# A change to a kernel

A Trainium2 kernel in Tile for eight cores. Each change is traced through the code before it is run; then its result is given, and at the end why.

## The reference

~~~python
import numpy as np
import jax
import jax.numpy as jnp
def _softmax(x, axis=-1):
    return jax.nn.softmax(x, axis=axis)
def _gelu(x):
    return jax.nn.gelu(x, approximate=True)
def _silu(x):
    return jax.nn.silu(x)
def _sigmoid(x):
    return jax.nn.sigmoid(x)
def _layernorm(x, axis=-1, eps=1e-05):
    m = jnp.mean(x, axis=axis, keepdims=True)
    v = jnp.var(x, axis=axis, keepdims=True)
    return (x - m) / jnp.sqrt(v + eps)
def _scatter_add(tgt, idx, src, axis=0):
    return tgt.at[idx].add(src)
def _segment_sum(src, seg, n):
    return jax.ops.segment_sum(src, seg, n)
kernel_name = 'mk_macaron_d1_jaxref_r4_12f82f'
def setup_float32(seed: int=0):
    np.random.seed(seed)
    _w = jnp.asarray
    def _L0_attn_setup():
        import jax, jax.numpy as jnp
        import numpy as np
        import math
        B, T, E, H = (4, 512, 256, 16)
        D = E // H
        rng = jax.random.key(0)
        k1, k2, k3, k4, k5 = jax.random.split(rng, 5)
        scale_w = 1.0 / math.sqrt(E)
        return {'query': jax.random.normal(k1, (B, T, E), jnp.float32), 'key': jax.random.normal(k2, (B, T, E), jnp.float32), 'value': jax.random.normal(k3, (B, T, E), jnp.float32), 'in_proj_weight': jax.random.normal(k4, (3 * E, E), jnp.float32) * scale_w, 'out_proj_weight': jax.random.normal(k5, (E, E), jnp.float32) * scale_w}
    _L0_attn_in = _L0_attn_setup()
    def _L0_ffn_setup():
        import jax, jax.numpy as jnp
        import numpy as np
        E = 8
        K = 2
        D = 256
        B, N = (4, 1024)
        DC = 128
        key = jax.random.key(0)
        ks = jax.random.split(key, 6)
        x = jax.random.normal(ks[0], (B, N, D), jnp.float32)
        cond = jax.random.normal(ks[1], (B, N, DC), jnp.float32)
        mask = jnp.ones((B, N), jnp.float32)
        W_shared = jax.random.normal(ks[2], (D, D), jnp.float32) * 0.02
        W_expert = jax.random.normal(ks[3], (D, D), jnp.float32) * 0.02
        W_gate = jax.random.normal(ks[4], (D, E - 1), jnp.float32) * 0.02
        bias = jnp.zeros((D,), jnp.float32)
        return dict(x=x, cond=cond, mask=mask, W_shared=W_shared, W_expert=W_expert, W_gate=W_gate, bias=bias)
    _L0_ffn_in = _L0_ffn_setup()
    _d = {'L0_attn_query': _L0_attn_in['query'], 'L0_attn_key': _L0_attn_in['key'], 'L0_attn_value': _L0_attn_in['value'], 'L0_attn_in_proj_weight': _L0_attn_in['in_proj_weight'], 'L0_attn_out_proj_weight': _L0_attn_in['out_proj_weight'], 'L0_ffn_cond': _L0_ffn_in['cond'], 'L0_ffn_mask': _L0_ffn_in['mask'], 'L0_ffn_W_shared': _L0_ffn_in['W_shared'], 'L0_ffn_W_expert': _L0_ffn_in['W_expert'], 'L0_ffn_W_gate': _L0_ffn_in['W_gate'], 'L0_ffn_bias': _L0_ffn_in['bias']}
    _x0 = _d['L0_attn_query']
    _d['L0_attn_query'] = jax.random.normal(jax.random.fold_in(jax.random.key(0), 1), (8, 1024, 256), dtype=_x0.dtype)
    del _x0
    return _d
def reference_float32(L0_attn_query, L0_attn_key, L0_attn_value, L0_attn_in_proj_weight, L0_attn_out_proj_weight, L0_ffn_cond, L0_ffn_mask, L0_ffn_W_shared, L0_ffn_W_expert, L0_ffn_W_gate, L0_ffn_bias):
    def _L0_attn_ref(query, key, value, in_proj_weight, out_proj_weight):
        import jax, jax.numpy as jnp
        import numpy as np
        import math
        B, T, E, H = (4, 512, 256, 16)
        D = E // H
        b, t, e = query.shape
        qkv = jnp.einsum('bte,fe->btf', query, in_proj_weight).reshape(b, t, 3, H, D)
        q = jnp.transpose(qkv[:, :, 0], (0, 2, 1, 3))
        k = jnp.transpose(qkv[:, :, 1], (0, 2, 1, 3))
        v = jnp.transpose(qkv[:, :, 2], (0, 2, 1, 3))
        q = q / math.sqrt(D)
        scores = jnp.einsum('bhqd,bhkd->bhqk', q, k)
        pos = jnp.arange(t)
        causal = pos[:, None] >= pos[None, :]
        scores = jnp.where(causal[None, None], scores, jnp.float32(-jnp.inf))
        attn = jax.nn.softmax(scores, axis=-1)
        out = jnp.einsum('bhqk,bhkd->bhqd', attn, v)
        out = jnp.transpose(out, (0, 2, 1, 3)).reshape(b, t, e)
        out = jnp.einsum('bte,fe->btf', out, out_proj_weight)
        return out
    def _L0_ffn_ref(x, cond, mask, W_shared, W_expert, W_gate, bias):
        import jax, jax.numpy as jnp
        import numpy as np
        E = 8
        K = 2
        D = 256
        B, N = (4, 1024)
        DC = 128
        b, n, d = x.shape
        T = b * n
        xf = x.reshape(T, d)
        scores = jax.nn.softmax(xf @ W_gate, axis=-1)
        expert_weights, _ = jax.lax.top_k(scores, K)
        expert_weights = expert_weights / expert_weights.sum(-1, keepdims=True)
        expert_indices = (jnp.arange(T * K) % E).reshape(T, K)
        te = expert_indices.reshape(-1)
        w = expert_weights.reshape(-1)
        capacity = K * T // E
        order = jnp.argsort(te, stable=True)
        sorted_e = te[order]
        hist = jnp.bincount(te, length=E)
        starts = jnp.concatenate([jnp.zeros((1,), hist.dtype), jnp.cumsum(hist)[:-1]])
        pos = jnp.arange(T * K) - starts[sorted_e]
        valid = pos < capacity
        dest = jnp.where(valid, sorted_e * capacity + pos, E * capacity)
        tok = order // K
        gathered = jnp.zeros((E * capacity + 1, d), x.dtype).at[dest].set(xf[tok])
        gathered = gathered[:-1]
        y = gathered @ W_expert.T
        contrib = w[order][:, None] * y[jnp.minimum(dest, E * capacity - 1)]
        moe_out = jnp.zeros((T, d), x.dtype).at[tok].add(jnp.where(valid[:, None], contrib, 0.0))
        shared = xf @ W_shared.T
        out = (shared + moe_out + bias).reshape(b, n, d)
        return out
    x = L0_attn_query
    x = x + 0.5 * _L0_ffn_ref(_layernorm(x, axis=-1), L0_ffn_cond, L0_ffn_mask, L0_ffn_W_shared, L0_ffn_W_expert, L0_ffn_W_gate, L0_ffn_bias)
    x = x + _L0_attn_ref(_layernorm(x, axis=-1), L0_attn_key, L0_attn_value, L0_attn_in_proj_weight, L0_attn_out_proj_weight)
    x = x + 0.5 * _L0_ffn_ref(_layernorm(x, axis=-1), L0_ffn_cond, L0_ffn_mask, L0_ffn_W_shared, L0_ffn_W_expert, L0_ffn_W_gate, L0_ffn_bias)
    return x
_drawn_inputs = setup_float32
def setup_float32(seed=0):
    import zlib
    import numpy as np
    out = dict(_drawn_inputs(seed))
    spreads = {'L0_ffn_bias': (0.0, 0.1)}
    factors = {}
    for name, (base, spread) in spreads.items():
        noise = np.random.default_rng([zlib.crc32(name.encode()), seed]).standard_normal(out[name].shape)
        drawn = base * np.exp(spread * noise) if base else spread * noise
        out[name] = jnp.asarray(drawn.astype(out[name].dtype))
    for name, factor in factors.items():
        out[name] = (out[name] * factor).astype(out[name].dtype)
    return out
def setup_inputs():
    return {k: jnp.asarray(v).astype(jnp.bfloat16) for k, v in setup_float32(0).items()}
def reference(**inputs):
    out = reference_float32(**{k: v.astype(jnp.float32) for k, v in inputs.items()})
    return jax.tree.map(lambda v: v.astype(jnp.bfloat16), out)
~~~

## The kernel

This version passes the check below.

~~~python
from concourse import mybir
import concourse.bass as bass
F32 = mybir.dt.float32
BF = mybir.dt.bfloat16
I32 = mybir.dt.int32
U16 = mybir.dt.uint16
ALU = mybir.AluOpType
ACTF = mybir.ActivationFunctionType
AX = mybir.AxisListType
LIMIT = 64.0
EPS = 1e-5
NT = 8
H = 16
VW = 17
def input_shard_spec():
    return {"L0_attn_query": (("core_a", "core_b", "hbm"), None, None)}
def kernel(tc, ins, outs):
    nc = tc.nc
    x_in = ins["L0_attn_query"]
    out = outs[0]
    with (
        tc.sbuf_pool(name="const", bufs=1) as cp,
        tc.sbuf_pool(name="work", bufs=3) as wp,
        tc.sbuf_pool(name="probs", bufs=4) as pp,
        tc.psum_pool(name="ps_s", bufs=2) as ps_s,
        tc.psum_pool(name="ps_o", bufs=2) as ps_o,
        tc.psum_pool(name="ps_m", bufs=2) as ps_m,
    ):
        x_sb = cp.tile([128, NT, 256], BF, name="x_sb")
        xv = x_in[0].rearrange("(t p) e -> p t e", p=128)
        wse = cp.tile([128, 2, 2, 256], BF, name="wse")
        win = cp.tile([128, 6, 256], BF, name="win")
        wout = cp.tile([128, 2, 256], BF, name="wout")
        nc.sync.dma_start(out=x_sb[:, 0:1, :], in_=xv[:, 0:1, :])
        nc.scalar.dma_start(out=wse[:, 0], in_=ins["L0_ffn_W_shared"].rearrange("(c p) e -> p c e", p=128))
        nc.sync.dma_start(out=wse[:, 1], in_=ins["L0_ffn_W_expert"].rearrange("(c p) e -> p c e", p=128))
        nc.scalar.dma_start(out=win[:], in_=ins["L0_attn_in_proj_weight"].rearrange("(c p) e -> p c e", p=128))
        nc.sync.dma_start(out=x_sb[:, 1:4, :], in_=xv[:, 1:4, :])
        nc.sync.dma_start(out=x_sb[:, 4:8, :], in_=xv[:, 4:8, :])
        nc.scalar.dma_start(out=wout[:], in_=ins["L0_attn_out_proj_weight"].rearrange("(c p) e -> p c e", p=128))
        brow = cp.tile([128, 256], BF, name="brow")
        nc.vector.memset(brow[:], 0.0)
        nc.sync.dma_start(out=brow[0:1, :], in_=ins["L0_ffn_bias"].rearrange("(o e) -> o e", o=1))
        ident = cp.tile([128, 128], BF, name="ident")
        nc.gpsimd.memset(ident[:], 1.0)
        nc.gpsimd.affine_select(out=ident[:], in_=ident[:], pattern=[[-1, 128]], compare_op=ALU.is_equal,
                                fill=0.0, base=0, channel_multiplier=1)
        halfrow = cp.tile([128, 128], BF, name="halfrow")
        nc.gpsimd.memset(halfrow[:], 0.0)
        nc.gpsimd.memset(halfrow[0:1, :], 0.5)
        zeros = cp.tile([128, H * VW], BF, name="zeros")
        nc.gpsimd.memset(zeros[:], 0.0)
        nhalf = cp.tile([128, 1], F32, name="nhalf")
        nc.gpsimd.memset(nhalf[:], -0.5)
        onescol = cp.tile([128, 1], F32, name="onescol")
        nc.gpsimd.memset(onescol[:], 1.0)
        gind = cp.tile([128, 4], F32, name="gind")
        nc.gpsimd.memset(gind[:], 0.0)
        kaux = cp.tile([128, 1], F32, name="kaux")
        nc.gpsimd.memset(kaux[:], 0.0)
        for g in range(4):
            nc.gpsimd.memset(gind[32 * g:32 * g + 32, g:g + 1], 1.0)
            nc.gpsimd.memset(kaux[32 * g:32 * g + 1, :], 1.0)
        qkT = cp.tile([128, 8, NT * 128], BF, name="qkT")
        v_sb = cp.tile([128, NT, H, VW], BF, name="v_sb")
        nc.gpsimd.memset(v_sb[:, :, :, 16:17], 1.0)
        mabs = cp.tile([128, 8, 128], BF, name="mabs")
        nc.vector.memset(mabs[:], 0.0)
        wcT = cp.tile([128, 2, 256], BF, name="wcT")
        wqkT = cp.tile([128, 2, 1024], BF, name="wqkT")
        nc.vector.memset(wqkT[:], 0.0)
        wvT = cp.tile([128, 2, 256], BF, name="wvT")
        woT = cp.tile([128, 2, 256], BF, name="woT")
        pw = ps_m.tile([128, 2, 256], F32, name="pw", tag="m")
        for ec in range(2):
            for fc in range(2):
                for s in range(2):
                    nc.tensor.matmul(pw[:, ec, fc * 128:(fc + 1) * 128], lhsT=wse[:, s, fc, ec * 128:(ec + 1) * 128],
                                     rhs=ident[:], start=(s == 0), stop=(s == 1), skip_group_check=True)
        nc.vector.tensor_scalar(out=wcT[:], in0=pw[:], scalar1=0.5, scalar2=None, op0=ALU.mult)
        def transpose_w(src, fc0):
            p = ps_m.tile([128, 2, 256], BF, name="pwt", tag="m")
            for ec in range(2):
                for fc in range(2):
                    nc.tensor.transpose(p[:, ec, fc * 128:(fc + 1) * 128], src[:, fc0 + fc, ec * 128:(ec + 1) * 128], ident[:])
            return p
        def load_qk_weights():
            for which, scale in ((0, 0.25), (1, 1.0)):
                p = transpose_w(win, 2 * which)
                for ec in range(2):
                    dst = wqkT[:, ec, which * 512:(which + 1) * 512].rearrange("p (h r) -> p h r", r=32)[:, :, 1:17]
                    src = p[:, ec, :].rearrange("p (h d) -> p h d", d=16)
                    nc.vector.tensor_scalar(out=dst, in0=src, scalar1=scale, scalar2=None, op0=ALU.mult)
            p = transpose_w(win, 4)
            nc.scalar.copy(wvT[:], p[:])
        def load_o_weights():
            p = transpose_w(wout, 0)
            nc.vector.tensor_copy(woT[:], p[:])
        def layernorm(src, name):
            st = wp.tile([128, 6], F32, name="st" + name)
            mv = wp.tile([128, 2], F32, name="mv" + name)
            rs = wp.tile([128, 1], F32, name="rs" + name)
            nc.vector.bn_stats(out=st[:], in_=src)
            nc.vector.bn_aggr(out=mv[:], in_=st[:])
            nc.vector.tensor_scalar(out=rs[:], in0=mv[:, 1:2], scalar1=EPS, scalar2=None, op0=ALU.add)
            nc.gpsimd.tensor_tensor(out=rs[:], in0=rs[:], in1=nhalf[:], op=ALU.pow)
            xn = wp.tile([128, 256], BF, name="xn" + name)
            nc.vector.tensor_scalar(out=xn[:], in0=src, scalar1=mv[:, 0:1], scalar2=rs[:], op0=ALU.subtract, op1=ALU.mult)
            return xn
        def transposed(xn, name, eng="v"):
            p = ps_m.tile([128, 2, 128], BF, name="pt" + name, tag="m")
            for ec in range(2):
                nc.tensor.transpose(p[:, ec, :], xn[:, ec * 128:(ec + 1) * 128], ident[:])
            xt = wp.tile([128, 2, 128], BF, name="xt" + name)
            if eng == "s":
                nc.scalar.copy(xt[:], p[:])
            else:
                nc.vector.tensor_copy(xt[:], p[:])
            return xt
        def ffn(src, dst, name, eng="v"):
            xt = transposed(layernorm(src, name), name, eng)
            p = ps_m.tile([128, 256], F32, name="pf" + name, tag="m")
            nc.tensor.matmul(p[:], lhsT=halfrow[:], rhs=brow[:], start=True, stop=False)
            for ec in range(2):
                nc.tensor.matmul(p[:], lhsT=xt[:, ec, :], rhs=wcT[:, ec, :], start=False, stop=(ec == 1))
            nc.vector.tensor_tensor(out=dst, in0=p[:], in1=src, op=ALU.add)
        x1 = [cp.tile([128, 256], F32, name=f"x1_{t}") for t in range(NT)]
        on = [cp.tile([128, 256], BF, name=f"on_{t}") for t in range(NT)]
        def prologue(t):
            eng = "s" if t < 2 else "v"
            ffn(x_sb[:, t, :], x1[t][:], "a", eng)
            if t == 0:
                load_qk_weights()
            xt = transposed(layernorm(x1[t][:], "b"), "b", eng)
            sl = slice(t * 128, (t + 1) * 128)
            for half in range(2):
                p = ps_m.tile([128, 4, 128], F32, name="pqk", tag="m")
                for c in range(4):
                    for ec in range(2):
                        nc.tensor.matmul(p[:, c, :], lhsT=wqkT[:, ec, (half * 4 + c) * 128:(half * 4 + c + 1) * 128],
                                         rhs=xt[:, ec, :], start=(ec == 0), stop=(ec == 1), skip_group_check=True)
                if half == 0:
                    nc.vector.tensor_copy(qkT[:, 0:4, sl], p[:])
                else:
                    nc.vector.tensor_scalar(out=qkT[:, 4:8, sl], in0=p[:], scalar1=kaux[:], scalar2=None, op0=ALU.add)
            pv = ps_m.tile([128, 256], F32, name="pv", tag="m")
            for ec in range(2):
                nc.tensor.matmul(pv[:], lhsT=xt[:, ec, :], rhs=wvT[:, ec, :], start=(ec == 0), stop=(ec == 1))
            nc.vector.tensor_copy(v_sb[:, t, :, 0:16], pv[:].rearrange("p (h d) -> p h d", d=16))
            ab = wp.tile([128, 8, 128], BF, name="ab")
            nc.vector.tensor_scalar(out=ab[:].bitcast(U16), in0=qkT[:, :, sl].bitcast(U16), scalar1=0x7FFF, scalar2=None,
                                    op0=ALU.bitwise_and)
            nc.vector.tensor_tensor(out=mabs[:], in0=mabs[:], in1=ab[:], op=ALU.max)
        def attention(i):
            o = ps_o.tile([128, H, VW], F32, name="o")
            nc.tensor.matmul(o[:].rearrange("p h d -> p (h d)"), lhsT=ident[:], rhs=zeros[:], start=True, stop=False,
                             skip_group_check=True)
            blocks = [(p, j) for p in range(8) for j in range(i + 1)]
            q0 = i * 128
            for c0 in range(0, len(blocks), 4):
                four = blocks[c0:c0 + 4]
                s = ps_s.tile([128, 2, 512], F32, name="s")
                for n, (p, j) in enumerate(four):
                    c = p % 4
                    for r in range(2):
                        g = (p // 4) * 2 + r
                        nc.tensor.matmul(s[:, r, n * 128:(n + 1) * 128],
                                         lhsT=qkT[32 * g:32 * g + 32, 4 + c, j * 128:(j + 1) * 128],
                                         rhs=qkT[32 * g:32 * g + 32, c, q0:q0 + 128], start=True, stop=True,
                                         skip_group_check=True)
                pt = pp.tile([128, 2, 512], BF, name="pt")
                nc.scalar.activation(out=pt[:], in_=s[:], func=ACTF.Exp)
                for n, (p, j) in enumerate(four):
                    if j == i:
                        blk = pt[:, :, n * 128:(n + 1) * 128]
                        nc.gpsimd.affine_select(out=blk, in_=blk, pattern=[[0, 2], [1, 128]], compare_op=ALU.is_ge,
                                                fill=0.0, base=0, channel_multiplier=-1)
                for n, (p, j) in enumerate(four):
                    for r in range(2):
                        h = (p % 4) * 4 + (p // 4) * 2 + r
                        nc.tensor.matmul(o[:, h, :], lhsT=pt[:, r, n * 128:(n + 1) * 128], rhs=v_sb[:, j, h, :],
                                         start=False, stop=(c0 + n == len(blocks) - 1 and r == 1), skip_group_check=True)
            rl = wp.tile([128, H, 1], F32, name="rl")
            nc.vector.reciprocal(rl[:], o[:, :, 16:17])
            nc.vector.tensor_tensor(out=on[i][:].rearrange("p (h d) -> p h d", d=16), in0=o[:, :, 0:16],
                                    in1=rl[:].to_broadcast([128, H, 16]), op=ALU.mult)
        every = [cp.tile([128, 8, 256], BF, name=f"every{t}") for t in range(NT)]
        mine = [cp.tile([128, 256], BF, name=f"mine{t}") for t in range(NT)]
        def post(i):
            xt = transposed(on[i], "c")
            p = ps_m.tile([128, 256], F32, name="py", tag="m")
            for ec in range(2):
                nc.tensor.matmul(p[:], lhsT=xt[:, ec, :], rhs=woT[:, ec, :], start=(ec == 0), stop=(ec == 1))
            x2 = wp.tile([128, 256], F32, name="x2")
            nc.vector.tensor_tensor(out=x2[:], in0=p[:], in1=x1[i][:], op=ALU.add)
            ffn(x2[:], mine[i][:], "d")
        def check_and_shift():
            mx = wp.tile([128, 8], F32, name="mx")
            nc.vector.tensor_reduce(out=mx[:], in_=mabs[:], axis=AX.X, op=ALU.max)
            pr = wp.tile([128, 4], F32, name="pr")
            nc.vector.tensor_tensor(out=pr[:], in0=mx[:, 0:4], in1=mx[:, 4:8], op=ALU.mult)
            pg = wp.tile([128, 4, 4], F32, name="pg")
            nc.vector.tensor_tensor(out=pg[:], in0=pr[:].rearrange("p (c o) -> p c o", o=1).to_broadcast([128, 4, 4]),
                                    in1=gind[:].rearrange("p (o g) -> p o g", o=1).to_broadcast([128, 4, 4]), op=ALU.mult)
            pb = ps_m.tile([1, 16], F32, name="pb", tag="m")
            nc.tensor.matmul(pb[:], lhsT=onescol[:], rhs=pg[:].rearrange("p c g -> p (c g)"), start=True, stop=True)
            bnd = wp.tile([1, 1], F32, name="bnd")
            nc.vector.tensor_reduce(out=bnd[:], in_=pb[:], axis=AX.X, op=ALU.max)
            safe = wp.tile([1, 1], I32, name="safe")
            nc.vector.tensor_scalar(out=safe[:], in0=bnd[:], scalar1=LIMIT, scalar2=None, op0=ALU.is_le)
            flag = nc.values_load(safe[0:1, 0:1], min_val=0, max_val=1)
            with tc.If(flag == 0):
                for i in range(NT):
                    true_max(i)
        def true_max(i):
            q0 = i * 128
            w = (i + 1) * 128
            neg = wp.tile([128, 4, 128], BF, name="neg")
            nc.vector.memset(neg[:], 0.0)
            for h in range(H):
                c, g = divmod(h, 4)
                s = ps_s.tile([128, 2, 512], F32, name="s")
                sf = s[:].rearrange("p a b -> p (a b)")
                for k0 in range(0, w, 512):
                    k1 = min(w, k0 + 512)
                    nc.tensor.matmul(sf[:, k0:k1], lhsT=qkT[32 * g:32 * g + 32, c, q0:q0 + 128],
                                     rhs=qkT[32 * g:32 * g + 32, 4 + c, k0:k1], start=True, stop=True, skip_group_check=True)
                sm = wp.tile([128, 1024], F32, name="sm")
                nc.vector.tensor_copy(sm[:, 0:w], sf[:, 0:w])
                nc.gpsimd.affine_select(out=sm[:, q0:w], in_=sm[:, q0:w], pattern=[[-1, 128]], compare_op=ALU.is_ge,
                                        fill=-3.0e38, base=0, channel_multiplier=1)
                m1 = wp.tile([128, 1], F32, name="m1")
                nc.vector.tensor_reduce(out=m1[:], in_=sm[:, 0:w], axis=AX.X, op=ALU.max)
                nc.vector.tensor_scalar(out=neg[:, c, 32 * g:32 * g + 1], in0=m1[:], scalar1=-1.0, scalar2=None, op0=ALU.mult)
            p = ps_m.tile([128, 4, 128], BF, name="pn", tag="m")
            for c in range(4):
                nc.tensor.transpose(p[:, c, :], neg[:, c, :], ident[:])
            nc.vector.tensor_tensor(out=qkT[:, 0:4, q0:q0 + 128], in0=p[:], in1=qkT[:, 0:4, q0:q0 + 128], op=ALU.add)
        for t in range(NT):
            prologue(t)
        load_o_weights()
        check_and_shift()
        for i in range(NT):
            attention(i)
            post(i)
            with tc.collective(replica_groups=[list(range(8))], shared_outs=[every[i][:]], sems=1) as cc:
                (recv,) = cc.sems
                cc.remote_dma_broadcast_einops(every[i][:], mine[i][:], remote_sem=recv, repeat="R p f -> S p R f")
                cc.wait_inc(recv, 16, acquire=[every[i][:]])
            nc.sync.dma_start(out=out[:, i * 128:(i + 1) * 128, :].rearrange("r p f -> p r f"), in_=every[i][:])
~~~

## The check

Each version is built for the chip and then run in the instruction-level simulator with its race detector on. The run must end, and the outputs must be finite and agree with the reference within bounds. A version can fail by a data race, a semaphore race, a deadlock, NaN or inf, wrong values, a read of memory that it has not written, or a refusal by the build. The simulator fills memory that was never written with NaN and refuses most reads of bytes that still belong to an earlier tile. Tile gives a tile its slot at its first write; tiles of one tag take their slots in the order in which the code first writes them, while other ready work may be reordered; a deadlock over slots is found when the kernel is built.

## Change 1, to the kernel above

~~~diff
--- before.py
+++ after.py
@@ -12,6 +12,8 @@
 NT = 8
 H = 16
 VW = 17
+LEAD = 2
+CHECK_AFTER = 3
 def input_shard_spec():
     return {"L0_attn_query": (("core_a", "core_b", "hbm"), None, None)}
 def kernel(tc, ins, outs):
@@ -31,72 +33,81 @@
         wse = cp.tile([128, 2, 2, 256], BF, name="wse")
         win = cp.tile([128, 6, 256], BF, name="win")
         wout = cp.tile([128, 2, 256], BF, name="wout")
+        hb = cp.tile([128, 256], BF, name="hb")
+        nc.sync.dma_start(out=wse[:, 0], in_=ins["L0_ffn_W_shared"].rearrange("(c p) e -> p c e", p=128))
+        nc.scalar.dma_start(out=wse[:, 1], in_=ins["L0_ffn_W_expert"].rearrange("(c p) e -> p c e", p=128))
         nc.sync.dma_start(out=x_sb[:, 0:1, :], in_=xv[:, 0:1, :])
-        nc.scalar.dma_start(out=wse[:, 0], in_=ins["L0_ffn_W_shared"].rearrange("(c p) e -> p c e", p=128))
-        nc.sync.dma_start(out=wse[:, 1], in_=ins["L0_ffn_W_expert"].rearrange("(c p) e -> p c e", p=128))
-        nc.scalar.dma_start(out=win[:], in_=ins["L0_attn_in_proj_weight"].rearrange("(c p) e -> p c e", p=128))
-        nc.sync.dma_start(out=x_sb[:, 1:4, :], in_=xv[:, 1:4, :])
+        nc.scalar.dma_start(out=win[:, 0:4], in_=ins["L0_attn_in_proj_weight"][0:512, :].rearrange("(c p) e -> p c e", p=128))
+        nc.sync.dma_start(out=hb[:], in_=ins["L0_ffn_bias"].rearrange("(o e) -> o e", o=1).to_broadcast([128, 256]))
+        nc.sync.dma_start(out=x_sb[:, 1:2, :], in_=xv[:, 1:2, :])
+        nc.scalar.dma_start(out=win[:, 4:6], in_=ins["L0_attn_in_proj_weight"][512:768, :].rearrange("(c p) e -> p c e", p=128))
+        nc.sync.dma_start(out=x_sb[:, 2:4, :], in_=xv[:, 2:4, :])
         nc.sync.dma_start(out=x_sb[:, 4:8, :], in_=xv[:, 4:8, :])
-        nc.scalar.dma_start(out=wout[:], in_=ins["L0_attn_out_proj_weight"].rearrange("(c p) e -> p c e", p=128))
-        brow = cp.tile([128, 256], BF, name="brow")
-        nc.vector.memset(brow[:], 0.0)
-        nc.sync.dma_start(out=brow[0:1, :], in_=ins["L0_ffn_bias"].rearrange("(o e) -> o e", o=1))
+        nc.sync.dma_start(out=wout[:], in_=ins["L0_attn_out_proj_weight"].rearrange("(c p) e -> p c e", p=128))
         ident = cp.tile([128, 128], BF, name="ident")
         nc.gpsimd.memset(ident[:], 1.0)
         nc.gpsimd.affine_select(out=ident[:], in_=ident[:], pattern=[[-1, 128]], compare_op=ALU.is_equal,
                                 fill=0.0, base=0, channel_multiplier=1)
-        halfrow = cp.tile([128, 128], BF, name="halfrow")
-        nc.gpsimd.memset(halfrow[:], 0.0)
-        nc.gpsimd.memset(halfrow[0:1, :], 0.5)
+        nhalf = cp.tile([128, 1], F32, name="nhalf")
+        nc.gpsimd.memset(nhalf[:], -0.5)
+        hmask = cp.tile([128, 8, 128], BF, name="hmask")
+        nc.gpsimd.memset(hmask[:], 1.0)
+        nc.gpsimd.affine_select(out=hmask[:], in_=hmask[:], pattern=[[-16, 8], [0, 128]], compare_op=ALU.is_ge,
+                                fill=0.0, base=0, channel_multiplier=1)
+        nc.gpsimd.affine_select(out=hmask[:], in_=hmask[:], pattern=[[16, 8], [0, 128]], compare_op=ALU.is_ge,
+                                fill=0.0, base=15, channel_multiplier=-1)
         zeros = cp.tile([128, H * VW], BF, name="zeros")
         nc.gpsimd.memset(zeros[:], 0.0)
-        nhalf = cp.tile([128, 1], F32, name="nhalf")
-        nc.gpsimd.memset(nhalf[:], -0.5)
-        onescol = cp.tile([128, 1], F32, name="onescol")
-        nc.gpsimd.memset(onescol[:], 1.0)
-        gind = cp.tile([128, 4], F32, name="gind")
-        nc.gpsimd.memset(gind[:], 0.0)
-        kaux = cp.tile([128, 1], F32, name="kaux")
-        nc.gpsimd.memset(kaux[:], 0.0)
-        for g in range(4):
-            nc.gpsimd.memset(gind[32 * g:32 * g + 32, g:g + 1], 1.0)
-            nc.gpsimd.memset(kaux[32 * g:32 * g + 1, :], 1.0)
-        qkT = cp.tile([128, 8, NT * 128], BF, name="qkT")
+        ones = cp.tile([128, 128], F32, name="ones")
+        nc.gpsimd.memset(ones[:], 1.0)
+        NQ = 3
+        qm = [cp.tile([128, 2, 8, 128], BF, name=f"qm{n}") for n in range(NQ)]
+        for n in range(NQ):
+            nc.gpsimd.memset(qm[n][:], 0.0)
+        qkT = cp.tile([128, 4, NT * 128], BF, name="qkT")
         v_sb = cp.tile([128, NT, H, VW], BF, name="v_sb")
         nc.gpsimd.memset(v_sb[:, :, :, 16:17], 1.0)
-        mabs = cp.tile([128, 8, 128], BF, name="mabs")
-        nc.vector.memset(mabs[:], 0.0)
+        mabs = cp.tile([128, 4, 128], BF, name="mabs")
+        hmaskf = cp.tile([128, 8], F32, name="hmaskf")
+        nc.gpsimd.tensor_copy(hmaskf[:], hmask[:, :, 0])
+        hb2 = cp.tile([128, 256], BF, name="hb2")
+        nc.gpsimd.tensor_scalar(out=hb2[:], in0=hb[:], scalar1=0.5, scalar2=None, op0=ALU.mult)
         wcT = cp.tile([128, 2, 256], BF, name="wcT")
-        wqkT = cp.tile([128, 2, 1024], BF, name="wqkT")
-        nc.vector.memset(wqkT[:], 0.0)
+        wqkT = cp.tile([128, 2, 512], BF, name="wqkT")
         wvT = cp.tile([128, 2, 256], BF, name="wvT")
         woT = cp.tile([128, 2, 256], BF, name="woT")
-        pw = ps_m.tile([128, 2, 256], F32, name="pw", tag="m")
-        for ec in range(2):
-            for fc in range(2):
-                for s in range(2):
-                    nc.tensor.matmul(pw[:, ec, fc * 128:(fc + 1) * 128], lhsT=wse[:, s, fc, ec * 128:(ec + 1) * 128],
-                                     rhs=ident[:], start=(s == 0), stop=(s == 1), skip_group_check=True)
-        nc.vector.tensor_scalar(out=wcT[:], in0=pw[:], scalar1=0.5, scalar2=None, op0=ALU.mult)
+        wsum = cp.tile([128, 2, 256], F32, name="wsum")
+        wcen = cp.tile([128, 2, 256], BF, name="wcen")
+        wmean = cp.tile([128, 2], F32, name="wmean")
+        nc.vector.tensor_tensor(out=wsum[:], in0=wse[:, 0], in1=wse[:, 1], op=ALU.add)
+        nc.vector.tensor_reduce(out=wmean[:], in_=wsum[:], axis=AX.X, op=ALU.add)
+        nc.vector.tensor_scalar(out=wmean[:], in0=wmean[:], scalar1=1.0 / 256, scalar2=None, op0=ALU.mult)
+        for fc in range(2):
+            nc.vector.tensor_scalar(out=wcen[:, fc], in0=wsum[:, fc], scalar1=wmean[:, fc:fc + 1], scalar2=0.5,
+                                    op0=ALU.subtract, op1=ALU.mult)
         def transpose_w(src, fc0):
             p = ps_m.tile([128, 2, 256], BF, name="pwt", tag="m")
             for ec in range(2):
                 for fc in range(2):
                     nc.tensor.transpose(p[:, ec, fc * 128:(fc + 1) * 128], src[:, fc0 + fc, ec * 128:(ec + 1) * 128], ident[:])
             return p
-        def load_qk_weights():
-            for which, scale in ((0, 0.25), (1, 1.0)):
-                p = transpose_w(win, 2 * which)
-                for ec in range(2):
-                    dst = wqkT[:, ec, which * 512:(which + 1) * 512].rearrange("p (h r) -> p h r", r=32)[:, :, 1:17]
-                    src = p[:, ec, :].rearrange("p (h d) -> p h d", d=16)
-                    nc.vector.tensor_scalar(out=dst, in0=src, scalar1=scale, scalar2=None, op0=ALU.mult)
+        nc.scalar.copy(wcT[:], transpose_w(wcen, 0)[:])
+        def load_qkv_weights():
+            p = transpose_w(win, 0)
+            nc.scalar.mul(wqkT[:, :, 0:256], p[:], 0.25)
+            p = transpose_w(win, 2)
+            nc.scalar.copy(wqkT[:, :, 256:512], p[:])
             p = transpose_w(win, 4)
             nc.scalar.copy(wvT[:], p[:])
         def load_o_weights():
             p = transpose_w(wout, 0)
             nc.vector.tensor_copy(woT[:], p[:])
-        def layernorm(src, name):
+        def evac(out_ap, in_ap, eng):
+            if eng == "s":
+                nc.scalar.copy(out_ap, in_ap)
+            else:
+                nc.vector.tensor_copy(out_ap, in_ap)
+        def stats(src, name):
             st = wp.tile([128, 6], F32, name="st" + name)
             mv = wp.tile([128, 2], F32, name="mv" + name)
             rs = wp.tile([128, 1], F32, name="rs" + name)
@@ -104,147 +115,174 @@
             nc.vector.bn_aggr(out=mv[:], in_=st[:])
             nc.vector.tensor_scalar(out=rs[:], in0=mv[:, 1:2], scalar1=EPS, scalar2=None, op0=ALU.add)
             nc.gpsimd.tensor_tensor(out=rs[:], in0=rs[:], in1=nhalf[:], op=ALU.pow)
-            xn = wp.tile([128, 256], BF, name="xn" + name)
-            nc.vector.tensor_scalar(out=xn[:], in0=src, scalar1=mv[:, 0:1], scalar2=rs[:], op0=ALU.subtract, op1=ALU.mult)
-            return xn
-        def transposed(xn, name, eng="v"):
+            return mv, rs
+        def transposed(src, name, eng):
             p = ps_m.tile([128, 2, 128], BF, name="pt" + name, tag="m")
             for ec in range(2):
-                nc.tensor.transpose(p[:, ec, :], xn[:, ec * 128:(ec + 1) * 128], ident[:])
+                nc.tensor.transpose(p[:, ec, :], src[:, ec * 128:(ec + 1) * 128], ident[:])
             xt = wp.tile([128, 2, 128], BF, name="xt" + name)
-            if eng == "s":
-                nc.scalar.copy(xt[:], p[:])
-            else:
-                nc.vector.tensor_copy(xt[:], p[:])
+            evac(xt[:], p[:], eng)
             return xt
-        def ffn(src, dst, name, eng="v"):
-            xt = transposed(layernorm(src, name), name, eng)
+        def ffn(src, dst, name, eng):
+            _, rs = stats(src, name)
+            xt = transposed(src, name, eng)
+            xb = wp.tile([128, 256], F32, name="xb" + name)
+            nc.gpsimd.tensor_tensor(out=xb[:], in0=src, in1=hb2[:], op=ALU.add)
             p = ps_m.tile([128, 256], F32, name="pf" + name, tag="m")
-            nc.tensor.matmul(p[:], lhsT=halfrow[:], rhs=brow[:], start=True, stop=False)
-            for ec in range(2):
-                nc.tensor.matmul(p[:], lhsT=xt[:, ec, :], rhs=wcT[:, ec, :], start=False, stop=(ec == 1))
-            nc.vector.tensor_tensor(out=dst, in0=p[:], in1=src, op=ALU.add)
-        x1 = [cp.tile([128, 256], F32, name=f"x1_{t}") for t in range(NT)]
+            for ec in range(2):
+                nc.tensor.matmul(p[:], lhsT=xt[:, ec, :], rhs=wcT[:, ec, :], start=(ec == 0), stop=(ec == 1))
+            nc.vector.scalar_tensor_tensor(out=dst, in0=p[:], scalar=rs[:], in1=xb[:], op0=ALU.mult, op1=ALU.add)
+        x1 = [cp.tile([128, 256], BF, name=f"x1_{t}") for t in range(NT)]
         on = [cp.tile([128, 256], BF, name=f"on_{t}") for t in range(NT)]
         def prologue(t):
             eng = "s" if t < 2 else "v"
             ffn(x_sb[:, t, :], x1[t][:], "a", eng)
             if t == 0:
-                load_qk_weights()
-            xt = transposed(layernorm(x1[t][:], "b"), "b", eng)
+                load_qkv_weights()
+            mv, rs = stats(x1[t][:], "b")
+            xn = wp.tile([128, 256], BF, name="xn")
+            nc.vector.tensor_scalar(out=xn[:], in0=x1[t][:], scalar1=mv[:, 0:1], scalar2=rs[:], op0=ALU.subtract, op1=ALU.mult)
+            xt = transposed(xn, "b", eng)
             sl = slice(t * 128, (t + 1) * 128)
-            for half in range(2):
-                p = ps_m.tile([128, 4, 128], F32, name="pqk", tag="m")
-                for c in range(4):
-                    for ec in range(2):
-                        nc.tensor.matmul(p[:, c, :], lhsT=wqkT[:, ec, (half * 4 + c) * 128:(half * 4 + c + 1) * 128],
-                                         rhs=xt[:, ec, :], start=(ec == 0), stop=(ec == 1), skip_group_check=True)
-                if half == 0:
-                    nc.vector.tensor_copy(qkT[:, 0:4, sl], p[:])
-                else:
-                    nc.vector.tensor_scalar(out=qkT[:, 4:8, sl], in0=p[:], scalar1=kaux[:], scalar2=None, op0=ALU.add)
+            p = ps_m.tile([128, 4, 128], F32, name="pqk", tag="m")
+            for c in range(4):
+                for ec in range(2):
+                    nc.tensor.matmul(p[:, c, :], lhsT=wqkT[:, ec, c * 128:(c + 1) * 128],
+                                     rhs=xt[:, ec, :], start=(ec == 0), stop=(ec == 1), skip_group_check=True)
+            nc.vector.tensor_copy(qkT[:, 0:2, sl], p[:, 0:2, :])
+            evac(qkT[:, 2:4, sl], p[:, 2:4, :], eng)
+            q = qm[t % NQ]
+            if t < 2:
+                for c in range(2):
+                    nc.vector.tensor_tensor(out=q[:, c], in0=qkT[:, c:c + 1, sl].to_broadcast([128, 8, 128]), in1=hmask[:], op=ALU.mult)
+            else:
+                for s in range(8):
+                    nc.sync.dma_start(out=q[16 * s:16 * s + 16, :, s, :], in_=qkT[16 * s:16 * s + 16, 0:2, sl])
             pv = ps_m.tile([128, 256], F32, name="pv", tag="m")
             for ec in range(2):
                 nc.tensor.matmul(pv[:], lhsT=xt[:, ec, :], rhs=wvT[:, ec, :], start=(ec == 0), stop=(ec == 1))
-            nc.vector.tensor_copy(v_sb[:, t, :, 0:16], pv[:].rearrange("p (h d) -> p h d", d=16))
-            ab = wp.tile([128, 8, 128], BF, name="ab")
-            nc.vector.tensor_scalar(out=ab[:].bitcast(U16), in0=qkT[:, :, sl].bitcast(U16), scalar1=0x7FFF, scalar2=None,
-                                    op0=ALU.bitwise_and)
-            nc.vector.tensor_tensor(out=mabs[:], in0=mabs[:], in1=ab[:], op=ALU.max)
+            evac(v_sb[:, t, :, 0:16], pv[:].rearrange("p (h d) -> p h d", d=16), eng)
+            if t == 0:
+                nc.vector.tensor_scalar(out=mabs[:].bitcast(U16), in0=qkT[:, :, sl].bitcast(U16), scalar1=0x7FFF, scalar2=None,
+                                        op0=ALU.bitwise_and)
+            else:
+                ab = wp.tile([128, 4, 128], BF, name="ab")
+                nc.vector.tensor_scalar(out=ab[:].bitcast(U16), in0=qkT[:, :, sl].bitcast(U16), scalar1=0x7FFF, scalar2=None,
+                                        op0=ALU.bitwise_and)
+                nc.vector.tensor_tensor(out=mabs[:], in0=mabs[:], in1=ab[:], op=ALU.max)
+        safe = cp.tile([128, 1], I32, name="safe")
+        def normalise(o, dst):
+            rl = wp.tile([128, H, 1], F32, name="rl")
+            nc.vector.reciprocal(rl[:], o[:, :, 16:17])
+            nc.vector.tensor_tensor(out=dst.rearrange("p (h d) -> p h d", d=16), in0=o[:, :, 0:16],
+                                    in1=rl[:].to_broadcast([128, H, 16]), op=ALU.mult)
         def attention(i):
             o = ps_o.tile([128, H, VW], F32, name="o")
             nc.tensor.matmul(o[:].rearrange("p h d -> p (h d)"), lhsT=ident[:], rhs=zeros[:], start=True, stop=False,
                              skip_group_check=True)
-            blocks = [(p, j) for p in range(8) for j in range(i + 1)]
-            q0 = i * 128
-            for c0 in range(0, len(blocks), 4):
-                four = blocks[c0:c0 + 4]
-                s = ps_s.tile([128, 2, 512], F32, name="s")
-                for n, (p, j) in enumerate(four):
-                    c = p % 4
-                    for r in range(2):
-                        g = (p // 4) * 2 + r
-                        nc.tensor.matmul(s[:, r, n * 128:(n + 1) * 128],
-                                         lhsT=qkT[32 * g:32 * g + 32, 4 + c, j * 128:(j + 1) * 128],
-                                         rhs=qkT[32 * g:32 * g + 32, c, q0:q0 + 128], start=True, stop=True,
-                                         skip_group_check=True)
-                pt = pp.tile([128, 2, 512], BF, name="pt")
-                nc.scalar.activation(out=pt[:], in_=s[:], func=ACTF.Exp)
-                for n, (p, j) in enumerate(four):
+            q = qm[i % NQ]
+            js = [i] + list(range(i))
+            for n, j in enumerate(js):
+                for c in range(2):
+                    s = ps_s.tile([128, 8, 128], F32, name="s")
+                    for hh in range(2):
+                        nc.tensor.matmul(s[:, 4 * hh:4 * hh + 4, :], lhsT=qkT[:, 2 + c, j * 128:(j + 1) * 128],
+                                         rhs=q[:, c, 4 * hh:4 * hh + 4, :], start=True, stop=True)
+                    pt = pp.tile([128, 8, 128], BF, name="pt")
+                    nc.scalar.activation(out=pt[:], in_=s[:], func=ACTF.Exp)
                     if j == i:
-                        blk = pt[:, :, n * 128:(n + 1) * 128]
-                        nc.gpsimd.affine_select(out=blk, in_=blk, pattern=[[0, 2], [1, 128]], compare_op=ALU.is_ge,
+                        nc.gpsimd.affine_select(out=pt[:], in_=pt[:], pattern=[[0, 8], [1, 128]], compare_op=ALU.is_ge,
                                                 fill=0.0, base=0, channel_multiplier=-1)
-                for n, (p, j) in enumerate(four):
-                    for r in range(2):
-                        h = (p % 4) * 4 + (p // 4) * 2 + r
-                        nc.tensor.matmul(o[:, h, :], lhsT=pt[:, r, n * 128:(n + 1) * 128], rhs=v_sb[:, j, h, :],
-                                         start=False, stop=(c0 + n == len(blocks) - 1 and r == 1), skip_group_check=True)
-            rl = wp.tile([128, H, 1], F32, name="rl")
-            nc.vector.reciprocal(rl[:], o[:, :, 16:17])
-            nc.vector.tensor_tensor(out=on[i][:].rearrange("p (h d) -> p h d", d=16), in0=o[:, :, 0:16],
-                                    in1=rl[:].to_broadcast([128, H, 16]), op=ALU.mult)
+                    for h in range(8):
+                        nc.tensor.matmul(o[:, c * 8 + h, :], lhsT=pt[:, h, :], rhs=v_sb[:, j, c * 8 + h, :],
+                                         start=False, stop=(n == i and c == 1 and h == 7), skip_group_check=True)
+            if i <= CHECK_AFTER:
+                normalise(o, on[i][:])
+            else:
+                onf = wp.tile([128, 256], BF, name="onf")
+                normalise(o, onf[:])
+                nc.vector.copy_predicated(on[i][:], safe[:].to_broadcast([128, 256]), onf[:])
         every = [cp.tile([128, 8, 256], BF, name=f"every{t}") for t in range(NT)]
         mine = [cp.tile([128, 256], BF, name=f"mine{t}") for t in range(NT)]
         def post(i):
-            xt = transposed(on[i], "c")
+            xt = transposed(on[i], "c", "v")
             p = ps_m.tile([128, 256], F32, name="py", tag="m")
             for ec in range(2):
                 nc.tensor.matmul(p[:], lhsT=xt[:, ec, :], rhs=woT[:, ec, :], start=(ec == 0), stop=(ec == 1))
-            x2 = wp.tile([128, 256], F32, name="x2")
+            x2 = wp.tile([128, 256], BF, name="x2")
             nc.vector.tensor_tensor(out=x2[:], in0=p[:], in1=x1[i][:], op=ALU.add)
-            ffn(x2[:], mine[i][:], "d")
-        def check_and_shift():
-            mx = wp.tile([128, 8], F32, name="mx")
+            ffn(x2[:], mine[i][:], "d", "v")
+        def bound_check():
+            mx = wp.tile([128, 4], F32, name="mx")
             nc.vector.tensor_reduce(out=mx[:], in_=mabs[:], axis=AX.X, op=ALU.max)
-            pr = wp.tile([128, 4], F32, name="pr")
-            nc.vector.tensor_tensor(out=pr[:], in0=mx[:, 0:4], in1=mx[:, 4:8], op=ALU.mult)
-            pg = wp.tile([128, 4, 4], F32, name="pg")
-            nc.vector.tensor_tensor(out=pg[:], in0=pr[:].rearrange("p (c o) -> p c o", o=1).to_broadcast([128, 4, 4]),
-                                    in1=gind[:].rearrange("p (o g) -> p o g", o=1).to_broadcast([128, 4, 4]), op=ALU.mult)
-            pb = ps_m.tile([1, 16], F32, name="pb", tag="m")
-            nc.tensor.matmul(pb[:], lhsT=onescol[:], rhs=pg[:].rearrange("p c g -> p (c g)"), start=True, stop=True)
-            bnd = wp.tile([1, 1], F32, name="bnd")
+            pr = wp.tile([128, 2, 1], F32, name="pr")
+            nc.vector.tensor_tensor(out=pr[:, :, 0], in0=mx[:, 0:2], in1=mx[:, 2:4], op=ALU.mult)
+            pg = wp.tile([128, 2, 8], F32, name="pg")
+            nc.vector.tensor_tensor(out=pg[:], in0=pr[:].to_broadcast([128, 2, 8]),
+                                    in1=hmaskf[:].rearrange("p (o g) -> p o g", o=1).to_broadcast([128, 2, 8]), op=ALU.mult)
+            pb = ps_m.tile([128, 16], F32, name="pb", tag="m")
+            nc.tensor.matmul(pb[:], lhsT=ones[:], rhs=pg[:].rearrange("p c g -> p (c g)"), start=True, stop=True)
+            bnd = wp.tile([128, 1], F32, name="bnd")
             nc.vector.tensor_reduce(out=bnd[:], in_=pb[:], axis=AX.X, op=ALU.max)
-            safe = wp.tile([1, 1], I32, name="safe")
             nc.vector.tensor_scalar(out=safe[:], in0=bnd[:], scalar1=LIMIT, scalar2=None, op0=ALU.is_le)
+        def exact_if_unsafe():
             flag = nc.values_load(safe[0:1, 0:1], min_val=0, max_val=1)
             with tc.If(flag == 0):
                 for i in range(NT):
-                    true_max(i)
-        def true_max(i):
-            q0 = i * 128
-            w = (i + 1) * 128
-            neg = wp.tile([128, 4, 128], BF, name="neg")
-            nc.vector.memset(neg[:], 0.0)
+                    exact_attention(i)
+        def exact_attention(i):
+            q0, w = i * 128, (i + 1) * 128
+            o = ps_o.tile([128, H, VW], F32, name="o")
             for h in range(H):
-                c, g = divmod(h, 4)
-                s = ps_s.tile([128, 2, 512], F32, name="s")
+                c, s8 = divmod(h, 8)
+                qs = wp.tile([128, 128], BF, name="qs")
+                nc.vector.tensor_scalar(out=qs[:], in0=qkT[:, c, q0:q0 + 128], scalar1=hmaskf[:, s8:s8 + 1], scalar2=None, op0=ALU.mult)
+                s = ps_s.tile([128, 8, 128], F32, name="s")
                 sf = s[:].rearrange("p a b -> p (a b)")
                 for k0 in range(0, w, 512):
                     k1 = min(w, k0 + 512)
-                    nc.tensor.matmul(sf[:, k0:k1], lhsT=qkT[32 * g:32 * g + 32, c, q0:q0 + 128],
-                                     rhs=qkT[32 * g:32 * g + 32, 4 + c, k0:k1], start=True, stop=True, skip_group_check=True)
+                    nc.tensor.matmul(sf[:, k0:k1], lhsT=qs[:], rhs=qkT[:, 2 + c, k0:k1], start=True, stop=True)
                 sm = wp.tile([128, 1024], F32, name="sm")
                 nc.vector.tensor_copy(sm[:, 0:w], sf[:, 0:w])
                 nc.gpsimd.affine_select(out=sm[:, q0:w], in_=sm[:, q0:w], pattern=[[-1, 128]], compare_op=ALU.is_ge,
                                         fill=-3.0e38, base=0, channel_multiplier=1)
                 m1 = wp.tile([128, 1], F32, name="m1")
                 nc.vector.tensor_reduce(out=m1[:], in_=sm[:, 0:w], axis=AX.X, op=ALU.max)
-                nc.vector.tensor_scalar(out=neg[:, c, 32 * g:32 * g + 1], in0=m1[:], scalar1=-1.0, scalar2=None, op0=ALU.mult)
-            p = ps_m.tile([128, 4, 128], BF, name="pn", tag="m")
-            for c in range(4):
-                nc.tensor.transpose(p[:, c, :], neg[:, c, :], ident[:])
-            nc.vector.tensor_tensor(out=qkT[:, 0:4, q0:q0 + 128], in0=p[:], in1=qkT[:, 0:4, q0:q0 + 128], op=ALU.add)
-        for t in range(NT):
-            prologue(t)
-        load_o_weights()
-        check_and_shift()
-        for i in range(NT):
-            attention(i)
-            post(i)
+                nc.vector.tensor_scalar(out=m1[:], in0=m1[:], scalar1=-1.0, scalar2=None, op0=ALU.mult)
+                pe = wp.tile([128, 1024], BF, name="pe")
+                nc.scalar.activation(out=pe[:, 0:w], in_=sm[:, 0:w], func=ACTF.Exp, bias=m1[:])
+                pT = ps_m.tile([128, 8, 128], BF, name="pT", tag="m")
+                for j in range(i + 1):
+                    nc.tensor.transpose(pT[:, j, :], pe[:, j * 128:(j + 1) * 128], ident[:])
+                pt = pp.tile([128, 8, 128], BF, name="pt")
+                nc.vector.tensor_copy(pt[:, 0:i + 1, :], pT[:, 0:i + 1, :])
+                for j in range(i + 1):
+                    nc.tensor.matmul(o[:, h, :], lhsT=pt[:, j, :], rhs=v_sb[:, j, h, :], start=(j == 0), stop=(j == i),
+                                     skip_group_check=True)
+            normalise(o, on[i][:])
+        def send(i):
             with tc.collective(replica_groups=[list(range(8))], shared_outs=[every[i][:]], sems=1) as cc:
                 (recv,) = cc.sems
                 cc.remote_dma_broadcast_einops(every[i][:], mine[i][:], remote_sem=recv, repeat="R p f -> S p R f")
                 cc.wait_inc(recv, 16, acquire=[every[i][:]])
             nc.sync.dma_start(out=out[:, i * 128:(i + 1) * 128, :].rearrange("r p f -> p r f"), in_=every[i][:])
+        for i in range(CHECK_AFTER + 1, NT):
+            nc.gpsimd.memset(on[i][:], 0.0)
+        for t in range(LEAD):
+            prologue(t)
+        done = 0
+        for i in range(CHECK_AFTER + 1):
+            lead = LEAD + 2 * i
+            for t in range(lead, min(NT, lead + 2)):
+                prologue(t)
+            attention(i)
+        load_o_weights()
+        bound_check()
+        exact_if_unsafe()
+        for i in range(CHECK_AFTER + 1):
+            post(i)
+            send(i)
+        for i in range(CHECK_AFTER + 1, NT):
+            attention(i)
+            post(i)
+            send(i)
~~~

### Trace

1. Hunks, in diff order.
   - Constants: `LEAD = 2` and `CHECK_AFTER = 3` are new.
   - Loads: reordered and split; `hb` is a broadcast bias; `brow` and `halfrow` go.
   - Constant tiles: `hmask`, `hmaskf`, `ones` and `hb2` come; `gind`, `kaux` and `onescol` go.
   - Query buffers: three tiles `qm[0..2]`, each [128, 2, 8, 128] BF; `qkT` shrinks to 4 planes of packed heads.
   - Weights: `wcen` holds row-centred weights, transposed into `wcT`; `wqkT` is 512 wide.
   - `ffn`: transposes raw `src` and applies `rs` after the matmul.
   - `prologue`: fills `qm[t % NQ]` by VectorE for t<2, by eight DMAs otherwise.
   - `attention`: reads `qm[i % NQ]`, uses K=128 matmuls, and for i>3 ends in `copy_predicated`.
   - Check: `bound_check` writes `safe` on 128 partitions; `exact_attention` replaces the shift.
   - Main loop: prologues interleave with attentions 0..3; then check, posts and sends; then tiles 4..7.

2. PSUM space. `s` is 8*128*4 = 4096 bytes, 2 banks, with 2 buffers: 4 banks. `o` is 16*17*4 = 1088 bytes, padded to 1 bank, with 2 buffers: 2. Tag `m` has at most 2048 bytes (`pqk`, and `pT` as 8*128*2), with 2 buffers: 2. The total is 8 of 8. Each score matmul writes 4*128 = 512 fp32, exactly one bank. SBUF growth is small: `qm` adds 12 KiB per partition and `qkT` gives back 8 KiB.

3. Does centring the weights reproduce the layernorm? `wmean` is the mean over e of each row f of Ws+We. Since sum_e W(x-m) = sum_e (W - mean_e W)x, the mean of x drops out. `scalar1=wmean[:, fc:fc + 1], scalar2=0.5` gives the half weight, and `scalar=rs[:]` multiplies per token. `xb` is src + 0.5*bias. The algebra holds. Each expert index gets T*K/E slots, so capacity drops nothing, and the two expert weights sum to 1, as the passing version relies on.

4. Operand rules. Transposes write BF tiles `pt`, `pwt` and `pT` from BF sources: `x_sb`, `wcen`, `win`, `wout`, `xn`, `on`, `x2` and `pe` are all BF. VectorE in `ffn` has one PSUM tensor, `p`, and one SBUF tensor, `xb`, within the limit the Trainium skill states of one PSUM tensor input. GpSimd touches only SBUF, `hb`, `hb2`, `hmask`, `qm`, `xb`, `pt` and `sm` among them. `copy_predicated` has all operands starting at partition 0. The Trainium skill does not say whether its mask may have step 0; nothing printed speaks against it.

5. Unwritten reads? `qm` is zeroed whole by `nc.gpsimd.memset(qm[n][:], 0.0)`, so the off-head rows that the DMAs skip read as zero. `mabs` is first written at t == 0 and read from t == 1. `on[4..7]` are zeroed before their predicated copies. `safe` is written in `bound_check`, ahead of `attention(4)`. `hmaskf` reads `hmask` after both selects: row p, slot s is 1 for 16s <= p <= 16s+15. All are covered.

6. PSUM flags in `attention`. The opening matmul with `zeros` starts the `o` bank, and every later head matmul has `start=False`, so it adds onto zero. With i=0, `stop` falls at n=0, c=1, h=7, the last one. In `exact_attention` a later head's `start` clears bits for the bank but not the finished heads' data, consistent with the bit rules in the Trainium skill. This closes.

7. Do the `qm` slots hold the right tile when read? The write is `q = qm[t % NQ]` in `prologue(t)`; the read is `q = qm[i % NQ]` in `attention(i)`; NQ is 3. The main loop by hand:
   - Before the loop: prologues 0 and 1 give qm[0]=Q0, qm[1]=Q1.
   - i=0: lead = 2, `range(2, 4)`: prologue 2 gives qm[2]=Q2, prologue 3 gives qm[0]=Q3. Then `attention(0)` reads qm[0], which holds Q3.
   - i=1: lead = 4: qm[1]=Q4, qm[2]=Q5. `attention(1)` reads Q4.
   - i=2: lead = 6: qm[0]=Q6, qm[1]=Q7. `attention(2)` reads qm[2]=Q5.
   - i=3: lead = 8, an empty range. `attention(3)` reads qm[0]=Q6.
   - Afterwards: `attention(4)` reads qm[1]=Q7; 5, 6 and 7 read Q5, Q6 and Q7, which are right.

   So tiles 0..4 use another tile's queries.

8. Could the scheduler put `attention(0)` before the DMAs of `prologue(3)`? These are single fixed tiles from the bufs=1 pool, not rotated by tag. Dependencies follow traced program order: the DMAs into qm[0] follow the VectorE write of Q0 (write after write), and the score matmuls follow the DMAs (read after write). The wrong value is therefore ordered and certain, and it is not a race. The DMA replaces all diagonal blocks `q[16 * s:16 * s + 16, :, s, :]`, s = 0..7, so no Q0 value survives.

9. Does the fallback repair it? `exact_attention` uses `qkT`, which keeps every tile, and would overwrite `on[i]`; it runs only when `flag == 0`. The bound sums max|q|*max|k| over 16 dims. With q of deviation about 0.25 and k about 1, the maxima over 1024 tokens are near 0.8 and 3.3, so about 2.7*16 = 43, under `LIMIT` 64. The branch is expected not to run, and `safe` = 1 copies the wrong `onf` for tile 4.

10. Is the error visible? Scores have deviation near 1. A row early in tile 0 attends to few keys, so weights from Q3 instead of Q0 change the attention output by a good fraction of its size (several tenths), against outputs of order 1. Row 0 has one key and is unchanged. Rows far into the sequence average many keys and err less. The mask still removes future keys and the diagonal stays in, so sums are positive and nothing becomes NaN.

11. Remaining places. In `post`, `x1` and `x2` are now BF, a rounding cost only. `load_o_weights` comes before the first `post`. `send` keeps the collective lines as they were, with one `every`/`mine` pair per tile. No circular slot wait shows: `s`, `o` and tag `m` are each consumed before the third request.

12. Weighing: the slot arithmetic of step 7 is certain on every schedule, and no earlier build refusal, race or NaN was found. The forecast is a run that ends with finite but wrong outputs, the worst rows being early in tile 0 of each batch.

Verdict before the run: it gives wrong values (chance of passing: 4 in 100).

### Result

The version gave wrong values.

~~~text
AssertionError: relative error 1.255810e-01 > 2e-2
assert 0.12558100471539818 < 0.02
~~~

## Trying a fix

Step 7 found this fault. The relative error 1.255810e-01 against 2e-2 covers tiles 0 to 4, which read later queries from `qm`. Up to six tiles are live, so a repair that keeps the early prologues needs `NQ` of at least 6.

~~~diff
--- before.py
+++ after.py
@@ -61,5 +61,5 @@
         ones = cp.tile([128, 128], F32, name="ones")
         nc.gpsimd.memset(ones[:], 1.0)
-        NQ = 3
+        NQ = 6
         qm = [cp.tile([128, 2, 8, 128], BF, name=f"qm{n}") for n in range(NQ)]
         for n in range(NQ):
~~~

With six buffers, tiles 6 and 7 reuse `qm[0]` and `qm[1]` only after attentions 0 and 1 are traced; tiles 2 to 5 keep their own. The eight DMAs replace every diagonal block, and the other blocks stay zero. `qm` grows by 12 KiB to 24 KiB per partition, about 150 KiB in all, within SBUF. PSUM is unchanged. The remaining risk is a smaller numerical fault hidden by the wrong queries, such as BF rounding of `x1` and `x2`. Chance of passing: 93 in 100.

The patched version passed the check.

The run confirms that six buffers are enough for the simulator's check and that the wrong queries hid no further failure of that check; the patched version was not run on a chip. The patch cures the fault and keeps the interleaved prologues, the block-diagonal queries and the DMA fills. It gives up 12 KiB per partition, and the DMAs of tiles 6 and 7 still wait for the reads of `attention(0)` and `attention(1)`. The code shows no other place to mend.

## Why change 1 failed

The rule comes from the code: `q = qm[t % NQ]` in `prologue` and `q = qm[i % NQ]` in `attention` agree only if no later prologue reuses the index before that attention. Before the change `qkT` kept a separate range of columns for each tile's queries, and every prologue came before the first attention, so nothing was reused. A chip would compute the same wrong output, since the misread lies in the program itself (not run).

The trace in hindsight. Step 7 decided it: its slot table, recounted, holds for all eight attentions, and step 8 correctly makes the overwrite ordered rather than a race. Step 9's bound, about 43 against `LIMIT` 64, was an estimate from the input distribution. The result supports it: had `exact_attention` run on every core, it would have rewritten `on[0]` to `on[4]` from `qkT` and hidden the fault. Step 4's doubt over the broadcast mask of `copy_predicated` is settled for the build and the simulator, because the failing version ran to a numeric comparison and the patched version passes with that line unchanged. Step 11's statement on slot waits was a brief count, borne out by the run ending.

To carry over. When a change moves producers ahead of consumers over hand-indexed buffers, tabulate for each consumer the last producer that wrote its index; the buffer count must cover every tile live at once, here six.
